# A change to a kernel

A Trainium2 kernel in Tile for eight cores. Each change is traced through the code before it is run; then its result is given, and at the end why.

## The inputs

From the reference program:

~~~python
kernel_name = 'mk_seq_preln_d1_jaxref_r4_43890f'
_drawn_inputs = setup_float32
def setup_float32(seed: int=0):
    np.random.seed(seed)
    _w = jnp.asarray
    def _L0_attn_setup():
        import jax, jax.numpy as jnp
        import numpy as np
        HEADS = 32
        key = jax.random.key(0)
        ks = jax.random.split(key, 5)
        H = 1024
        B, S = (2, 512)
        w_scale = 1.0 / np.sqrt(H)
        return {'x': jax.random.normal(ks[0], (B, S, H), dtype=jnp.float32), 'attn_qkvw': jax.random.normal(ks[1], (H, 3 * H), dtype=jnp.float32) * w_scale, 'attn_qkvb': jax.random.normal(ks[2], (3 * H,), dtype=jnp.float32) * 0.02, 'attn_ow': jax.random.normal(ks[3], (H, H), dtype=jnp.float32) * w_scale, 'attn_ob': jax.random.normal(ks[4], (H,), dtype=jnp.float32) * 0.02}
    _L0_attn_in = _L0_attn_setup()
    def _L0_ffn_setup():
        import jax, jax.numpy as jnp
        import numpy as np
        D = 1024
        F = 2752
        B, S = (4, 512)
        key = jax.random.key(0)
        k_x, k_g, k_u, k_d = jax.random.split(key, 4)
        scale = 0.02
        return {'x': jax.random.normal(k_x, (B, S, D), dtype=jnp.float32), 'W_gate': jax.random.normal(k_g, (F, D), dtype=jnp.float32) * scale, 'W_up': jax.random.normal(k_u, (F, D), dtype=jnp.float32) * scale, 'W_down': jax.random.normal(k_d, (D, F), dtype=jnp.float32) * scale}
    _L0_ffn_in = _L0_ffn_setup()
    _d = {'L0_attn_x': _L0_attn_in['x'], 'L0_attn_attn_qkvw': _L0_attn_in['attn_qkvw'], 'L0_attn_attn_qkvb': _L0_attn_in['attn_qkvb'], 'L0_attn_attn_ow': _L0_attn_in['attn_ow'], 'L0_attn_attn_ob': _L0_attn_in['attn_ob'], 'L0_ffn_W_gate': _L0_ffn_in['W_gate'], 'L0_ffn_W_up': _L0_ffn_in['W_up'], 'L0_ffn_W_down': _L0_ffn_in['W_down']}
    _x0 = _d['L0_attn_x']
    _d['L0_attn_x'] = jax.random.normal(jax.random.fold_in(jax.random.key(0), 1), (2, 1024, 1024), dtype=_x0.dtype)
    del _x0
    return _d
def setup_float32(seed=0):
    import zlib
    import numpy as np
    out = dict(_drawn_inputs(seed))
    spreads = {}
    factors = {'L0_attn_attn_qkvb': 2.756, 'L0_attn_attn_ob': 2.815}
    for name, (base, spread) in spreads.items():
        noise = np.random.default_rng([zlib.crc32(name.encode()), seed]).standard_normal(out[name].shape)
        drawn = base * np.exp(spread * noise) if base else spread * noise
        out[name] = jnp.asarray(drawn.astype(out[name].dtype))
    for name, factor in factors.items():
        out[name] = (out[name] * factor).astype(out[name].dtype)
    return out
def setup_inputs():
    return {k: jnp.asarray(v).astype(jnp.bfloat16) for k, v in setup_float32(0).items()}
~~~

## The kernel

This version passes the check below.

~~~python
import math
import concourse.bass as bass
import concourse.tile as tile
from concourse import mybir
from concourse.libnrt import PhysicalAddress, get_dma_mask_from_physical, logical_to_physical_core_id
from concourse.masks import make_identity
BF = mybir.dt.bfloat16
F32 = mybir.dt.float32
ALU = mybir.AluOpType
ACTF = mybir.ActivationFunctionType
ET = mybir.EngineType
GROUPS = [list(range(8))]
EPS = 1e-5
HD = 32
SCALE = 1.0 / math.sqrt(HD)
FS = 384
BANK = 2048
SAFE = 60.0
def input_shard_spec():
    return {
        "L0_attn_x": ("core_a", None, None),
        "L0_ffn_W_down": (("core_a", "core_b", "hbm"), None),
    }
def f_chunks():
    return [(c // 3, 128 * (c % 3), 128) for c in range(21)] + [(7, 320, 64)]
def mask_to(src_logical, dst_logical):
    return get_dma_mask_from_physical(
        logical_to_physical_core_id(src_logical), logical_to_physical_core_id(dst_logical)
    )
def address(logical):
    return PhysicalAddress.from_phys(logical_to_physical_core_id(logical))
def kernel(tc: tile.TileContext, ins: dict, outs: list) -> None:
    nc = tc.nc
    x = ins["L0_attn_x"]
    qkvw = ins["L0_attn_attn_qkvw"]
    qkvb = ins["L0_attn_attn_qkvb"]
    ow = ins["L0_attn_attn_ow"]
    ob = ins["L0_attn_attn_ob"]
    wg_in = ins["L0_ffn_W_gate"]
    wu_in = ins["L0_ffn_W_up"]
    wd_in = ins["L0_ffn_W_down"]
    out = outs[0]
    fcs = f_chunks()
    with tc.sbuf_pool(name="big", bufs=1) as pool, tc.psum_pool(name="ps", bufs=1) as ps, tc.manual_schedule():
        def T(name, shape, dt, off):
            return pool.tile(shape, dt, name=name, offset=off)
        def PS(name, shape, dt, bank):
            return ps.tile(shape, dt, name=name, offset=bank * BANK)
        U0 = 49152
        XT0, XH0 = U0, U0 + 16384
        junk = T("junk", [128, 1024], BF, U0 + 32768)
        un = T("un", [128, 3, 1024], BF, U0 + 34816)
        gn = T("gn", [128, 3, 1024], BF, U0 + 40960)
        ST0 = U0 + 47104
        B0 = 2 * 49152
        xT = T("xT", [128, 8, 8, 128], BF, B0)
        wqkv = T("wqkv", [128, 3, 8, 256], BF, B0 + 16384)
        gT = T("gT", [128, 3, 8, 128], BF, B0 + 28672)
        uT = T("uT", [128, 3, 8, 128], BF, B0 + 34816)
        obb = T("obb", [128, 1024], BF, B0 + 40960)
        Wo = T("Wo", [128, 8, 1024], BF, B0 + 45056)
        o = B0 + 61440
        ident = T("ident", [128, 128], BF, o); o += 256
        base = T("base", [128, 1], F32, o); o += 32
        qkb = T("qkb", [128, 4], BF, o); o += 32
        bvT = T("bvT", [128, 4, 2], BF, o); o += 32
        RC0 = o; o += 192
        ST2 = o; o += 256
        bones = T("bones", [128, 4], BF, o); o += 32
        nm = T("nm", [128, 4], F32, o); o += 32
        nmb = T("nmb", [128, 4], BF, o); o += 32
        g4 = T("g4", [128, 4], F32, o); o += 32
        g2 = T("g2", [128, 2], F32, o); o += 32
        flag = T("flag", [128, 1], mybir.dt.int32, o); o += 32
        flagb = T("flagb", [128, 1], BF, o); o += 32
        flags = T("flags", [128, 1], mybir.dt.int32, o); o += 32
        ones1 = T("ones1", [128, 128], BF, o); o += 256
        A0 = o
        QT = T("QT", [128, 2, 1024], BF, A0)
        KT = T("KT", [128, 2, 1024], BF, A0 + 4096)
        VA = T("VA", [128, 8, 8, 33], BF, A0 + 8192)
        ctx = {
            "a": T("ctxa", [128, 2, 4, 128], BF, A0 + 12416),
            "b": T("ctxb", [128, 1, 4, 128], BF, A0 + 14464),
            "c": T("ctxc", [128, 1, 4, 128], BF, A0 + 15488),
        }
        blocks = {"a": (0, 1), "b": (0,), "c": (1,)}
        P0 = A0 + 16512
        NP = 3
        Y0 = P0 + 2048 * NP
        y1 = [T(f"y1{q}", [128, 1024], F32, Y0 + 4096 * q) for q in range(2)]
        X2 = T("X2", [128, 8, 256], BF, Y0 + 8192)
        xo = [None, None]
        def load_xo(qh):
            xo[qh] = T(f"xo{qh}", [128, 1024], BF, B0 + 8192 if qh else Y0 + 4096)
            nc.sync.dma_start(out=xo[qh][:], in_=x[0, bass.ds(hsel * 128 + qh * 512, 128), :])
        xt = [T(f"x{t}", [128, 1024], BF, XT0 + 2048 * t) for t in range(8)]
        xsrc = x[0, :, :].rearrange("(t p) d -> t p d", p=128)
        for t in range(4):
            nc.sync.dma_start(out=xt[t][:], in_=xsrc[t])
        pid = nc.sync.partition_id()
        hsel = pid % 4
        def load_w(j):
            nc.sync.dma_start(
                out=wqkv[:, j, :, :],
                in_=qkvw[:, bass.ds(hsel * 256 + 1024 * j, 256)].rearrange("(k p) c -> p k c", p=128),
            )
        nc.vector.memset(base[:], -0.5)
        make_identity(nc, ident[:])
        nc.vector.memset(VA[:, :, :, 32:33], 1.0)
        nc.vector.memset(bones[:], 0.0)
        nc.vector.memset(ones1[0:1, :], 1.0)
        for r in range(4):
            nc.vector.memset(bones[32 * r : 32 * r + 32, r : r + 1], 1.0)
        load_w(1)
        for t in (4, 5):
            nc.sync.dma_start(out=xt[t][:], in_=xsrc[t])
        load_w(0)
        for j in range(2):
            nc.sync.dma_start(
                out=qkb[:, 2 * j : 2 * j + 2],
                in_=qkvb[bass.ds(hsel * 256 + 1024 * j, 256)].rearrange("(c p) -> p c", p=128),
            )
        for t in (6, 7):
            nc.sync.dma_start(out=xt[t][:], in_=xsrc[t])
        load_w(2)
        row0 = nc.s_assert_within(
            pid * FS - (pid // 7) * 320, 0, 2752 - FS, skip_runtime_bounds_check_because="pid <= 7 gives 2368 at most"
        )
        for (wt, src) in ((gn, wg_in), (un, wu_in)):
            nc.sync.dma_start(out=wt[:], in_=src[bass.ds(row0, FS), :].rearrange("(c p) d -> p c d", p=128))
        nc.sync.dma_start(out=Wo[:], in_=ow[:, :].rearrange("(k p) d -> p k d", p=128))
        nc.sync.dma_start(out=obb[:], in_=ob[:].partition_broadcast(128))
        load_xo(0)
        nc.sync.dma_start(out=bvT[:], in_=qkvb[2048:3072].rearrange("(g c p) -> p g c", p=128, c=2))
        mvs = [T(f"mv{t}", [128, 4], F32, ST0 + 96 * t + 64) for t in range(8)]
        def pow_(mv):
            nc.gpsimd.tensor_tensor(mv[:, 3:4], mv[:, 1:2], base[:], op=ALU.pow)
        def stats_dve(t):
            st = T(f"st{t}", [128, 2, 6], F32, ST0 + 96 * t)
            for hh in range(2):
                nc.vector.bn_stats(st[:, hh, :], xt[t][:, hh * 512 : (hh + 1) * 512])
            nc.vector.bn_aggr(mvs[t][:, 0:2], st[:])
            nc.vector.tensor_scalar_add(mvs[t][:, 1:2], mvs[t][:, 1:2], EPS)
            nc.vector.tensor_scalar_mul(mvs[t][:, 2:3], mvs[t][:, 0:1], -1.0)
        xh = [None] * 8
        def norm(t, eng):
            xh[t] = T(f"xh{t}", [128, 1024], BF, XH0 + 2048 * t)
            eng.tensor_scalar(xh[t][:], xt[t][:], mvs[t][:, 2:3], mvs[t][:, 3:4], op0=ALU.add, op1=ALU.mult)
        def tr_x(t, bank, on_act):
            pt = PS("ptx", [128, 8, 128], BF, bank)
            for k in range(8):
                nc.tensor.transpose(pt[:, k, :], xh[t][:, k * 128 : (k + 1) * 128], ident[:])
            (nc.scalar.copy if on_act else nc.vector.tensor_copy)(xT[:, t, :, :], pt[:])
        turn, free_banks = [0], [(2, 5, 7)]
        def qk_mm(pq, j, c, t0, t1):
            for k in range(8):
                nc.tensor.matmul(
                    pq,
                    lhsT=wqkv[:, j, k, c * 128 : (c + 1) * 128],
                    rhs=xT[:, t0 // 128 : t1 // 128, k, :],
                    start=(k == 0),
                    stop=(k == 7),
                )
        def qk_evac(pq, j, c, t0, t1, on_act=False):
            bias = qkb[:, (0 if j else 2) + c : (1 if j else 3) + c]
            if j == 1:
                dst = KT[:, c, t0:t1]
            else:
                dst = QT[:, c, t0:t1].rearrange("p (m a) -> p m a", m=4)
                pq = pq.rearrange("p (a m) -> p m a", m=4)
            if on_act:
                nc.scalar.activation(dst, pq, ACTF.Identity, bias=bias)
            else:
                nc.vector.tensor_scalar_add(dst, pq, bias)
        def fill_bank():
            turn[0] += 1
            return free_banks[0][turn[0] % len(free_banks[0])]
        def qk_half(j, c, u, bank=None):
            pq = PS("pq", [128, 512], F32, fill_bank() if bank is None else bank)
            qk_mm(pq[:, 0:256], j, c, u * 256, u * 256 + 256)
            if j == 1:
                qk_evac(pq[:, 0:256], j, c, u * 256, u * 256 + 256)
            else:
                n, v = divmod(u, 2)
                dst = QT[:, c, n * 512 : (n + 1) * 512].rearrange("p (m a) -> p m a", m=4)[:, :, 64 * v : 64 * v + 64]
                nc.vector.tensor_scalar_add(
                    dst, pq[:, 0:256].rearrange("p (a m) -> p m a", m=4), qkb[:, 2 + c : 3 + c]
                )
        def v_unit(c, t0, bank=None):
            pq = PS("pq", [128, 4, 128], F32, fill_bank() if bank is None else bank)
            for i in range(2):
                for k in range(8):
                    nc.tensor.matmul(
                        pq[:, i, :],
                        lhsT=xT[:, t0 + i, k, :],
                        rhs=wqkv[:, 2, k, c * 128 : (c + 1) * 128],
                        start=(k == 0),
                        stop=(k == 7),
                    )
            nc.vector.tensor_copy(
                VA[:, t0 : t0 + 2, 4 * c : 4 * c + 4, 0:32], pq[:, 0:2, :].rearrange("p t (h d) -> p t h d", d=32)
            )
        def tr_unit(nat, dst, c):
            pt = PS("ptx", [128, 8, 128], BF, fill_bank())
            for k in range(8):
                nc.tensor.transpose(pt[:, k, :], nat[:, c, k * 128 : (k + 1) * 128], ident[:])
            nc.vector.tensor_copy(dst[:, c, :, :], pt[:])
        def keep_warm(n):
            pq = PS("pq", [128, 512], F32, fill_bank())
            nc.tensor.matmul(pq[:, 0:n], lhsT=ident[:], rhs=KT[:, 0, 0:n], start=True, stop=True)
        groups = [
            [(0, 0), (1, 0)],
            [(2, 0), (3, 0)],
            [(4, 0), (5, 0), (6, 0)],
            [(7, 0), (0, 1), (1, 1)],
            [(2, 1), (3, 1), (4, 1)],
            [(5, 1), (6, 1), (7, 1)],
        ]
        accs = {}
        pend = []
        def scores(i):
            g, kb = divmod(i, 8)
            n = len(groups[g])
            s = PS("s", [128, n, 512], F32, 3 * (i % 2))
            for j, (h, qh) in enumerate(groups[g]):
                c, r = divmod(h, 4)
                nc.tensor.matmul(
                    s[:, j, :],
                    lhsT=KT[32 * r : 32 * r + 32, c, kb * 128 : (kb + 1) * 128],
                    rhs=QT[32 * r : 32 * r + 32, c, qh * 512 : (qh + 1) * 512],
                    start=True,
                    stop=True,
                )
            p = T("p", [128, n, 512], BF, P0 + (2048 * (i % 3) if i < 16 else 3072 * (i % 2)))
            nc.scalar.activation(p[:], s[:], ACTF.Exp, scale=SCALE)
            pend.append((g, kb, p))
        def pv():
            g, kb, p = pend.pop(0)
            items = groups[g]
            n = len(items)
            if kb == 0:
                accs[g] = PS("acc", [128, 4, 3, 33], F32, 6)
            acc = accs[g]
            first = True
            for j, (h, qh) in enumerate(items):
                for qb in range(4):
                    nc.tensor.matmul(
                        acc[:, qb, j, :],
                        lhsT=p[:, j, qb * 128 : (qb + 1) * 128],
                        rhs=VA[:, kb, h, :],
                        start=(kb == 0 and first),
                        stop=(kb == 7),
                        skip_group_check=True,
                    )
                    first = False
            if kb == 7:
                rc = T("rc", [128, 4, 3, 1], F32, RC0 + 64 * (g % 2))
                nc.vector.reciprocal(rc[:, :, 0:n], acc[:, :, 0:n, 32:33])
                j = 0
                while j < n:
                    c, r = divmod(items[j][0], 4)
                    qh = items[j][1]
                    e = j + 1
                    while e < n and items[e][1] == qh and items[e][0] // 4 == c:
                        e += 1
                    w = e - j
                    dst = ctx["a"][:, c] if qh == 0 else ctx["bc"[c]][:, 0]
                    nc.vector.tensor_tensor(
                        dst[:, :, 32 * r : 32 * (r + w)].rearrange("p m (h d) -> p m h d", d=32),
                        acc[:, :, j:e, 0:32],
                        rc[:, :, j:e].broadcast_to([128, 4, w, 32]),
                        op=ALU.mult,
                    )
                    j = e
        sqs = {}
        def square(i):
            src = (KT, QT)[i // 2][:, i % 2, :]
            sqs[i] = T("sq", [128, 1024], BF, Y0 + 2048 * (i // 2) + 8192 * (i % 2))
            nc.vector.tensor_tensor(sqs[i][:], src, src, op=ALU.mult)
        def norms(c):
            pn = PS("pn", [128, 512], F32, fill_bank())
            nc.tensor.matmul(pn[:, 64:512], lhsT=ident[:], rhs=KT[:, 0, 64:512], start=True, stop=True)
            for j in range(2):
                for t in range(8):
                    nc.tensor.matmul(
                        pn[:, 32 * j + 4 * t : 32 * j + 4 * t + 4],
                        lhsT=sqs[2 * j + c][:, t * 128 : (t + 1) * 128],
                        rhs=bones[:],
                        start=True,
                        stop=True,
                        skip_group_check=True,
                    )
            nc.vector.reduce_max(
                nm[:, 2 * c : 2 * c + 2], pn[:, 0:64].rearrange("p (j n) -> p j n", j=2), axis=mybir.AxisListType.X
            )
        def unsafe_flag():
            nc.vector.tensor_copy(nmb[:], nm[:])
            pn = PS("pm", [128, 4, 128], F32, fill_bank())
            nc.tensor.matmul(pn[:], lhsT=ident[:], rhs=KT[:, 0, 0:512], start=True, stop=True)
            for i in range(4):
                nc.tensor.matmul(pn[0:1, i, :], lhsT=nmb[:, i : i + 1], rhs=ident[:], start=True, stop=True)
            nc.vector.reduce_max(g4[0:1, :], pn[0:1, :, :], axis=mybir.AxisListType.X)
            nc.vector.tensor_tensor(g2[0:1, :], g4[0:1, 0:3:2], g4[0:1, 1:4:2], op=ALU.mult)
            nc.vector.tensor_tensor(g2[0:1, 0:1], g2[0:1, 0:1], g2[0:1, 1:2], op=ALU.max)
            nc.vector.tensor_scalar(flagb[0:1, :], g2[0:1, 0:1], (SAFE / SCALE) ** 2, None, op0=ALU.is_gt)
            nc.vector.tensor_scalar(flag[0:1, :], g2[0:1, 0:1], (SAFE / SCALE) ** 2, None, op0=ALU.is_gt)
        def flag_everywhere():
            pn = PS("pm", [128, 512], F32, fill_bank())
            for n in (512, 384):
                nc.tensor.matmul(pn[:, 0:n], lhsT=ident[:], rhs=KT[:, 0, 0:n], start=True, stop=True)
            nc.tensor.matmul(pn[:, 0:1], lhsT=ones1[0:1, :], rhs=flagb[0:1, :], start=True, stop=True)
            nc.vector.tensor_copy(flags[:], pn[:, 0:1])
        unsafe = [None]
        def load_flag():
            unsafe[0] = nc.values_load(
                flag[0:1, 0:1], min_val=0, max_val=1,
                skip_runtime_bounds_check_because="a comparison gives 0 or 1",
            )
        side = T("side", [128, 2, 2, 4, 128], BF, B0 + 22528)
        spill = nc.dram_tensor("spill", [2, 128, 2048], BF, kind="Internal")
        def redo():
            qf, kf = (t[:].rearrange("p c t -> p (c t)") for t in (QT, KT))
            vf = VA[:].rearrange("p k h d -> p k (h d)")
            sf = side[:].rearrange("p c q m f -> p (c q m f)")
            with tc.If(unsafe[0] > 0, preferred_fallthrough_block=True, name="redo"):
                nc.sync.dma_start(out=spill[0, :, :], in_=qf)
                nc.sync.dma_start(out=spill[1, :, :], in_=kf)
                with tc.For_i(0, 2) as c, tc.For_i(0, 4) as r:
                    qs = T("qs", [128, 1024], BF, Y0 + 8192)
                    ks = T("ks", [128, 2, 512], BF, Y0)
                    rows = bass.ds(r * 32, 32)
                    nc.sync.dma_start(out=qs[0:32, :], in_=spill[0, rows, bass.ds(c * 1024, 1024)])
                    nc.sync.dma_start(
                        out=ks[0:32].rearrange("p n t -> p (n t)"), in_=spill[1, rows, bass.ds(c * 1024, 1024)]
                    )
                    with tc.For_i(0, 8) as i:
                        s = PS("rs", [128, 2, 512], F32, 3)
                        for n in range(2):
                            nc.tensor.matmul(
                                s[:, n, :],
                                lhsT=qs[0:32, bass.ds(i * 128, 128)],
                                rhs=ks[0:32, n, :],
                                start=True,
                                stop=True,
                            )
                        mx = T("mx", [128, 2], F32, RC0 + 128)
                        nc.vector.reduce_max(mx[:, 0:1], s[:], axis=mybir.AxisListType.XY)
                        nc.vector.tensor_scalar_mul(mx[:, 1:2], mx[:, 0:1], -SCALE)
                        p = T("rp", [128, 1024], BF, B0 + 26624)
                        nc.scalar.activation(
                            p[:], s[:].rearrange("p a b -> p (a b)"), ACTF.Exp, bias=mx[:, 1:2], scale=SCALE
                        )
                        pt = PS("rt", [128, 8, 128], BF, 5)
                        for k in range(8):
                            nc.tensor.transpose(pt[:, k, :], p[:, k * 128 : (k + 1) * 128], ident[:])
                        pT = T("rpT", [128, 8, 128], BF, Y0 + 2048)
                        nc.vector.tensor_copy(pT[:], pt[:])
                        acc = PS("ra", [128, 33], F32, 7)
                        for k in range(8):
                            nc.tensor.matmul(
                                acc[:],
                                lhsT=pT[:, k, :],
                                rhs=vf[:, k, bass.ds(c * 132 + r * 33, 33)],
                                start=(k == 0),
                                stop=(k == 7),
                            )
                        rc = T("rrc", [128, 1], F32, RC0 + 160)
                        nc.vector.reciprocal(rc[:], acc[:, 32:33])
                        nc.vector.tensor_scalar_mul(
                            sf[:, bass.ds(c * 1024 + i * 128 + r * 32, 32)], acc[:, 0:32], rc[:]
                        )
                nc.vector.tensor_copy(ctx["a"][:], side[:, :, 0, :, :])
        def choose(key):
            c = "bc".index(key)
            nc.vector.copy_predicated(
                ctx[key][:, 0].rearrange("p m f -> p (m f)"),
                flags[:].broadcast_to([128, 512]),
                side[:, c, 1, :, :].rearrange("p m f -> p (m f)"),
            )
        crs = {}
        def exchange(key, off):
            src = ctx[key]
            nq = src.shape[1]
            cr = crs[key] = T(f"cr{key}", [128, nq, 4, 128], BF, B0 + off)
            with tc.collective(replica_groups=GROUPS, shared_outs=[cr[:]], sems=1, stream=f"ctx{off}") as cc:
                for arm in tc.SwitchCoreId([ET.Pool], n=128):
                    rank = arm.logical % 8
                    first = arm.logical - rank % 4
                    g = rank % 4
                    for j in range(4):
                        pa = address(first + j)
                        cc.remote_dma(
                            cr[32 * g : 32 * g + 32, :, :, :].rearrange("p q m f -> p (q m f)"),
                            src[32 * j : 32 * j + 32, :, :, :].rearrange("p q m f -> p (q m f)"),
                            remote_sem=cc.sems[0],
                            pid=pa.pnc,
                            routing_id=pa.rid,
                            dma_engine_mask=mask_to(arm.logical, first + j),
                        )
                    total = sum(mask_to(first + j, arm.logical).bit_count() for j in range(4))
                    cc.wait_inc(cc.sems[0], total, acquire=[cr[:]])
        CTs = {}
        xh2 = [None, None]
        mv2 = [None, None]
        st2 = [None, None]
        def add_ob(qh):
            nc.vector.tensor_tensor(xo[qh][:], xo[qh][:], obb[:], op=ALU.add)
        def ct_unit(key, off):
            cr = crs[key]
            cs = blocks[key]
            CTs[key] = T(f"CT{key}", [128, 4, len(cs), 128], BF, B0 + off)
            pt = PS("ptx", [128, 2, 4, 128], BF, fill_bank())
            for i in range(len(cs)):
                for m in range(4):
                    nc.tensor.transpose(pt[:, i, m, :], cr[:, i, m, :], ident[:])
            for i, c in enumerate(cs):
                nc.vector.tensor_tensor(
                    CTs[key][:, :, i, :].rearrange("p g (a m) -> p m g a", m=4),
                    pt[:, i, :, :].rearrange("p m (g a) -> p m g a", g=4),
                    bvT[:, :, c : c + 1].unsqueeze(1).broadcast_to([128, 4, 4, 32]),
                    op=ALU.add,
                )
        def o_unit(key, n, w=512):
            qh = 0 if key == "a" else 1
            cs = blocks[key]
            pq = PS("pq", [128, 512], F32, fill_bank())
            cols = slice(n * w, (n + 1) * w)
            for i, c in enumerate(cs):
                for g in range(4):
                    nc.tensor.matmul(
                        pq[:, 0:w],
                        lhsT=CTs[key][:, g, i, :],
                        rhs=Wo[:, 2 * g + c, cols],
                        start=(i == 0 and g == 0),
                        stop=(i == len(cs) - 1 and g == 3),
                    )
            nc.vector.tensor_tensor(
                y1[qh][:, cols], pq[:, 0:w], (y1[qh] if key == "c" else xo[qh])[:, cols], op=ALU.add
            )
            if key != "b":
                if n == 0:
                    st2[qh] = T(f"st2{qh}", [128, 4, 6], F32, ST2 + 128 * qh)
                nc.vector.bn_stats(st2[qh][:, n, :], y1[qh][:, cols])
        def ln2(qh):
            mv = mv2[qh] = T(f"mv2{qh}", [128, 4], F32, ST2 + 128 * qh + 96)
            nc.vector.bn_aggr(mv[:, 0:2], st2[qh][:, 0 : 2 if qh else 4, :])
            nc.vector.tensor_scalar_add(mv[:, 1:2], mv[:, 1:2], EPS)
            pow_(mv)
        def ln2_norm(qh):
            mv = mv2[qh]
            xh2[qh] = T(f"xh2{qh}", [128, 1024], BF, B0 + 12288 + 2048 * qh)
            for hh in range(2):
                cols = slice(hh * 512, (hh + 1) * 512)
                nc.vector.tensor_scalar(
                    xh2[qh][:, cols], y1[qh][:, cols], mv[:, 0:1], mv[:, 3:4], op0=ALU.subtract, op1=ALU.mult
                )
        def x2_unit(qh):
            pt = PS("ptx", [128, 8, 128], BF, fill_bank())
            for k in range(8):
                nc.tensor.transpose(pt[:, k, :], xh2[qh][:, k * 128 : (k + 1) * 128], ident[:])
            for kh in range(2):
                (nc.vector.tensor_copy if qh == 0 or kh else nc.scalar.copy)(
                    X2[:, kh * 4 : kh * 4 + 4, qh * 128 : (qh + 1) * 128], pt[:, kh * 4 : kh * 4 + 4, :]
                )
        def gather(dst, src):
            with tc.collective(replica_groups=GROUPS, shared_outs=[dst], sems=1) as cc:
                inc = cc.remote_dma_broadcast_einops(dst, src, remote_sem=cc.sems[0], repeat="R p f -> S p R f")
                cc.wait_inc(cc.sems[0], inc, acquire=[dst])
        Ws = [[None] * 3, [None] * 3]
        def gather_gu(i, c):
            W = Ws[i][c] = T(f"W{i}{c}", [128, 8, 8, 128], BF, (0, U0)[i] + 16384 * c)
            gather(W[:].rearrange("p r k f -> p r (k f)"), (gT, uT)[i][:, c, :, :].rearrange("p k f -> p (k f)"))
        def stats_act_sum(t):
            nc.scalar.activation(junk[:], xt[t][:], ACTF.Copy, accum_out=mvs[t][:, 0:1])
            nc.gpsimd.tensor_scalar_mul(mvs[t][:, 2:3], mvs[t][:, 0:1], -1.0 / 1024)
        def stats_act_var(t):
            nc.scalar.activation(junk[:], xt[t][:], ACTF.Square, bias=mvs[t][:, 2:3], accum_out=mvs[t][:, 0:1])
            nc.gpsimd.tensor_scalar(mvs[t][:, 1:2], mvs[t][:, 0:1], 1.0 / 1024, EPS, op0=ALU.mult, op1=ALU.add)
        def warm_up(n):
            pw = PS("warm", [128, 128], F32, 0)
            for _ in range(n):
                nc.tensor.matmul(pw[:], lhsT=ident[:], rhs=ident[:], start=True, stop=True)
        warm_up(54)
        stats_dve(0)
        stats_act_sum(1)
        pow_(mvs[0])
        stats_act_var(1)
        stats_dve(2)
        pow_(mvs[1])
        norm(0, nc.vector)
        stats_act_sum(3)
        pow_(mvs[2])
        norm(1, nc.vector)
        norm(2, nc.vector)
        stats_act_var(3)
        pow_(mvs[3])
        tr_x(0, 1, False)
        tr_x(1, 2, True)
        warm_up(6)
        tr_x(2, 3, True)
        norm(3, nc.vector)
        stats_dve(4)
        pow_(mvs[4])
        norm(4, nc.gpsimd)
        warm_up(6)
        tr_x(3, 4, True)
        q0 = PS("pq", [128, 512], F32, 6)
        k0 = [PS("pq", [128, 256], F32, b) for b in (7, 5)]
        qk_mm(q0[:, 0:256], 0, 0, 0, 256)
        qk_mm(k0[0][:], 1, 0, 0, 256)
        qk_mm(q0[:, 256:512], 0, 0, 256, 512)
        qk_evac(k0[0][:], 1, 0, 0, 256, on_act=True)
        qk_evac(q0[:], 0, 0, 0, 512, on_act=True)
        qk_mm(k0[1][:], 1, 0, 256, 512)
        qk_evac(k0[1][:], 1, 0, 256, 512, on_act=True)
        stats_dve(5)
        pow_(mvs[5])
        norm(5, nc.gpsimd)
        stats_dve(6)
        pow_(mvs[6])
        def trw(i):
            nat, dst = ((gn, gT), (un, uT))[i // 3]
            tr_unit(nat, dst, i % 3)
        def load_dn():
            nonlocal dn
            dn = T("dn", [128, 2816], BF, B0 + 16384)
            nc.vector.memset(dn[:, 2752:2816], 0.0)
            nc.sync.dma_start(out=dn[:, 0:2752], in_=wd_in[:, :])
        def qk(j, c, u, bank=None):
            return lambda: qk_half(j, c, u, bank)
        def v(c, t0, bank=None):
            return lambda: v_unit(c, t0, bank)
        def o_(key, n, w=512):
            return lambda: o_unit(key, n, w)
        before = {
            0: [v(0, 0), lambda: stats_dve(7), lambda: pow_(mvs[7]), lambda: norm(6, nc.vector)],
            1: [v(0, 2), lambda: norm(7, nc.vector)],
            2: [lambda: tr_x(4, 2, True), lambda: tr_x(5, 5, False)],
            3: [lambda: tr_x(6, 7, False)],
            4: [v(0, 4, 7)],
            5: [v(0, 6, 2)],
            6: [lambda: trw(0), lambda: gather_gu(0, 0)],
            7: [qk(0, 1, 0)],
            8: [lambda: trw(3), lambda: gather_gu(1, 0)],
            9: [qk(0, 1, 1)],
            10: [qk(1, 1, 0), lambda: square(0)],
            11: [v(1, 0)],
            12: [qk(1, 1, 1)],
            13: [v(1, 2)],
            14: [qk(1, 1, 2)],
            15: [v(1, 4)],
            17: [qk(1, 1, 3)],
            18: [v(1, 6)],
            19: [qk(0, 0, 2), lambda: square(1)],
            20: [lambda: trw(1), lambda: gather_gu(0, 1)],
            21: [qk(0, 0, 3)],
            22: [lambda: add_ob(0), lambda: keep_warm(256), lambda: square(2)],
            23: [lambda: trw(4)],
            24: [qk(0, 1, 2)],
            25: [lambda: norms(0)],
            26: [qk(0, 1, 3), lambda: square(3)],
            27: [lambda: trw(2)],
            28: [lambda: norms(1)],
            29: [unsafe_flag, lambda: nc.vector.memset(side[:], 0.0)],
            32: [lambda: trw(5), load_flag],
            33: [lambda: keep_warm(512), lambda: keep_warm(256), redo],
            34: [flag_everywhere],
            36: [lambda: ct_unit("a", 4096)],
            37: [lambda: keep_warm(512), lambda: add_ob(1)],
            38: [o_("a", 0, 256)],
            39: [o_("a", 1, 256)],
            40: [o_("a", 2, 256)],
            41: [o_("a", 3, 256)],
            42: [lambda: keep_warm(512), lambda: ln2(0)],
            44: [lambda: ct_unit("b", 6144), lambda: ln2_norm(0)],
            45: [o_("b", 0)],
            46: [lambda: x2_unit(0)],
            47: [o_("b", 1)],
        }
        for i in range(8, 48):
            before.setdefault(i, [lambda: keep_warm(512)])
        after = {
            3: [qk(1, 0, 2, 5), lambda: tr_x(7, 2, True)],
            4: [qk(1, 0, 3, 5)],
            29: [lambda: load_xo(1), load_dn],
            33: [lambda: exchange("a", 43008)],
            40: [lambda: choose("b"), lambda: exchange("b", 2048)],
            42: [lambda: gather_gu(1, 1)],
        }
        dn = None
        for i in range(48):
            if i == 16:
                free_banks[0] = (7,)
            scores(i)
            for f in before.get(i, ()):
                f()
            if i == 16:
                pv()
            if i > 1:
                pv()
            for f in after.get(i, ()):
                f()
        hT = T("hT", [128, 22, 256], BF, A0)
        SG0 = A0 + 12416
        cnt = [0]
        def gu(ci, t0, t1):
            r, f0, w = fcs[ci]
            n = t1 - t0
            pg = PS("pg", [128, 2, 256], F32, cnt[0] % 4)
            sg = T("sg", [128, 256], BF, SG0 + 512 * (cnt[0] % 2))
            cnt[0] += 1
            if w == 64:
                lo, hi = slice(0, 64), slice(64, 128)
                for k in range(8):
                    for gi, rows in enumerate((lo, hi)):
                        nc.tensor.matmul(
                            pg[rows, 0, 0:n],
                            lhsT=Ws[gi][f0 // 128][:, r, k, f0 % 128 : f0 % 128 + w],
                            rhs=X2[:, k, t0:t1],
                            start=(k == 0),
                            stop=(k == 7),
                            skip_group_check=True,
                        )
                nc.scalar.activation(sg[hi, 0:n], pg[lo, 0, 0:n], ACTF.Silu)
                nc.vector.tensor_tensor(hT[lo, ci, t0:t1], sg[hi, 0:n], pg[hi, 0, 0:n], op=ALU.mult)
                return
            for gi in range(2):
                for k in range(8):
                    nc.tensor.matmul(
                        pg[:, gi, 0:n],
                        lhsT=Ws[gi][f0 // 128][:, r, k, :],
                        rhs=X2[:, k, t0:t1],
                        start=(k == 0),
                        stop=(k == 7),
                    )
            nc.scalar.activation(sg[:, 0:n], pg[:, 0, 0:n], ACTF.Silu)
            nc.vector.tensor_tensor(hT[:, ci, t0:t1], sg[:, 0:n], pg[:, 1, 0:n], op=ALU.mult)
        order = sorted(range(22), key=lambda ci: (fcs[ci][1] // 128, ci))
        gu(order[0], 0, 128)
        pv()
        free_banks[0] = (6, 7)
        choose("c")
        exchange("c", 3072)
        gather_gu(0, 2)
        gather_gu(1, 2)
        E = 13
        for ci in order[1:5]:
            gu(ci, 0, 128)
        ct_unit("c", 7168)
        gu(order[5], 0, 128)
        o_unit("c", 0)
        o_unit("c", 1)
        ln2(1)
        ln2_norm(1)
        gu(order[6], 0, 128)
        dT = T("dT", [128, 22, 128], BF, P0)
        nc.vector.memset(hT[64:128, 21, :], 0.0)
        for c0 in range(0, 22, 4):
            pt = PS("ptd", [128, 4, 128], BF, 4 + c0 // 4 % 4)
            m = min(4, 22 - c0)
            for i in range(m):
                f0 = (c0 + i) * 128
                nc.tensor.transpose(pt[:, i, :], dn[:, f0 : f0 + 128], ident[:])
            nc.scalar.copy(dT[:, c0 : c0 + m, :], pt[:, 0:m, :])
        for ci in order[7 : E - 1]:
            gu(ci, 0, 128)
        x2_unit(1)
        gu(order[E - 1], 0, 128)
        Wd = T("Wd", [128, 8, 22, 128], BF, B0)
        gather(Wd[:].rearrange("p r k f -> p r (k f)"), dT[:].rearrange("p k f -> p (k f)"))
        for ci in order[E:]:
            gu(ci, 0, 256)
        for ci in order[:E]:
            gu(ci, 128, 256)
        pieces = [(0, 0, (512,)), (0, 512, (256, 256)), (1, 0, (256, 256)), (1, 512, (256,)), (1, 768, (128, 128))]
        gaths, off = [], 0
        for i, (tb, c0, ws) in enumerate(pieces):
            gaths.append(T(f"gath{i}", [128, 8, sum(ws)], BF, off))
            off += 16 * sum(ws)
        own = T("own", [128, 2, 16], BF, P0)
        nc.vector.memset(own[:], 0.0)
        with tc.collective(
            replica_groups=GROUPS, shared_outs=[g[:] for g in gaths] + [own[:]], sems=len(pieces)
        ) as cc:
            bank = 0
            for i, (tb, c0, ws) in enumerate(pieces):
                w0 = 0
                for w in ws:
                    cols = slice(w0, w0 + w)
                    fin = gaths[i][:, 0, cols]
                    po = PS("po", [128, 512], F32, 4 + bank % 4)
                    bank += 1
                    for ci, (r, f0, fw) in enumerate(fcs):
                        nc.tensor.matmul(
                            po[:, 0:w],
                            lhsT=hT[:, ci, tb * 128 : (tb + 1) * 128],
                            rhs=Wd[:, (c0 + w0) // 128 : (c0 + w0 + w) // 128, ci, :],
                            start=(ci == 0),
                            stop=(ci == 21),
                        )
                    nc.vector.tensor_tensor(fin, po[:, 0:w], y1[tb][:, c0 + w0 : c0 + w0 + w], op=ALU.add)
                    w0 += w
                    for arm in tc.SwitchCoreId([ET.Pool, ET.SP, ET.Activation], n=128):
                        rank = arm.logical % 8
                        root = arm.logical - rank
                        pa = address(root)
                        if rank:
                            cc.remote_dma(
                                gaths[i][:, rank, cols],
                                fin,
                                remote_sem=cc.sems[i],
                                pid=pa.pnc,
                                routing_id=pa.rid,
                                dma_engine_mask=mask_to(arm.logical, root),
                            )
                            continue
                        total = len(ws) * sum(mask_to(root + r, root).bit_count() for r in range(1, 8))
                        if i == 0:
                            cc.remote_dma(
                                own[:, 1, :],
                                own[:, 0, :],
                                remote_sem=cc.sems[i],
                                pid=pa.pnc,
                                routing_id=pa.rid,
                                dma_engine_mask=mask_to(root, root),
                            )
                            total += mask_to(root, root).bit_count()
                        if w0 < sum(ws):
                            continue
                        cc.wait_inc(cc.sems[i], total, acquire=[gaths[i][:]])
                        for b in range(2):
                            (nc.sync, nc.scalar)[b].dma_start(
                                out=out[b, tb * 512 : (tb + 1) * 512, c0 : c0 + w0].rearrange("(g j) d -> j g d", g=4),
                                in_=gaths[i][:, 4 * b : 4 * b + 4, :],
                            )
~~~

## The check

Each version is built for the chip and then run in the instruction-level simulator with its race detector on. The run must end, and the outputs must be finite and agree with the reference within bounds. A version can fail by a data race, a semaphore race, a deadlock, NaN or inf, wrong values, a read of memory that it has not written, or a refusal by the build. The simulator fills memory that was never written with NaN and refuses most reads of bytes that still belong to an earlier tile. Tile gives a tile its slot at its first write; tiles of one tag take their slots in the order in which the code first writes them, while other ready work may be reordered; a deadlock over slots is found when the kernel is built. The race detector takes semaphore waits and drains, with what follows from them, as order. Queue order serves between TensorE's matmuls and transposes, except in the row-tile case below; on another engine it does not order a compute instruction's write after an earlier compute instruction's read, whatever the distance. It also counts as data races, when nothing orders them, two engines on one PSUM bank and 32-partition quadrant, reads included; two matmuls from different row tiles of one tiling mode into one bank and quadrant; and two Pool instructions in which different Q7 cores both read or both write the same 16 partitions, the cores being counted from each operand's start partition. A wait on an engine's compute instruction covers its earlier compute instructions. Most reads of SBUF or PSUM bytes last written under another tensor's name are refused, padding included.

## Change 1, to the kernel above

~~~diff
--- before.py
+++ after.py
@@ -55,8 +55,8 @@
         B0 = 2 * 49152
         xT = T("xT", [128, 8, 8, 128], BF, B0)
         wqkv = T("wqkv", [128, 3, 8, 256], BF, B0 + 16384)
-        gT = T("gT", [128, 3, 8, 128], BF, B0 + 28672)
-        uT = T("uT", [128, 3, 8, 128], BF, B0 + 34816)
+        gT = [T(f"gT{c}", [128, 8, 128], BF, B0 + 28672 + 2048 * c) for c in range(3)]
+        uT = [T(f"uT{c}", [128, 8, 128], BF, B0 + 34816 + 2048 * c) for c in range(3)]
         obb = T("obb", [128, 1024], BF, B0 + 40960)
         Wo = T("Wo", [128, 8, 1024], BF, B0 + 45056)
         o = B0 + 61440
@@ -205,7 +205,7 @@
             pt = PS("ptx", [128, 8, 128], BF, fill_bank())
             for k in range(8):
                 nc.tensor.transpose(pt[:, k, :], nat[:, c, k * 128 : (k + 1) * 128], ident[:])
-            nc.vector.tensor_copy(dst[:, c, :, :], pt[:])
+            nc.vector.tensor_copy(dst[c][:], pt[:])
         def keep_warm(n):
             pq = PS("pq", [128, 512], F32, fill_bank())
             nc.tensor.matmul(pq[:, 0:n], lhsT=ident[:], rhs=KT[:, 0, 0:n], start=True, stop=True)
@@ -470,7 +470,7 @@
         Ws = [[None] * 3, [None] * 3]
         def gather_gu(i, c):
             W = Ws[i][c] = T(f"W{i}{c}", [128, 8, 8, 128], BF, (0, U0)[i] + 16384 * c)
-            gather(W[:].rearrange("p r k f -> p r (k f)"), (gT, uT)[i][:, c, :, :].rearrange("p k f -> p (k f)"))
+            gather(W[:].rearrange("p r k f -> p r (k f)"), (gT, uT)[i][c][:].rearrange("p k f -> p (k f)"))
         def stats_act_sum(t):
             nc.scalar.activation(junk[:], xt[t][:], ACTF.Copy, accum_out=mvs[t][:, 0:1])
             nc.gpsimd.tensor_scalar_mul(mvs[t][:, 2:3], mvs[t][:, 0:1], -1.0 / 1024)
@@ -527,6 +527,13 @@
             dn = T("dn", [128, 2816], BF, B0 + 16384)
             nc.vector.memset(dn[:, 2752:2816], 0.0)
             nc.sync.dma_start(out=dn[:, 0:2752], in_=wd_in[:, :])
+        dtmp = [T(f"dtmp{t}", [128, 8, 128], BF, B0 + off) for t, off in enumerate((28672, 30720, 10240))]
+        def tr_dn(t):
+            pt = PS("ptx", [128, 8, 128], BF, fill_bank())
+            m = min(8, 22 - 8 * t)
+            for i in range(m):
+                nc.tensor.transpose(pt[:, i, :], dn[:, (8 * t + i) * 128 : (8 * t + i + 1) * 128], ident[:])
+            nc.vector.tensor_copy(dtmp[t][:, 0:m, :], pt[:, 0:m, :])
         def qk(j, c, u, bank=None):
             return lambda: qk_half(j, c, u, bank)
         def v(c, t0, bank=None):
@@ -567,7 +574,9 @@
             33: [lambda: keep_warm(512), lambda: keep_warm(256), redo],
             34: [flag_everywhere],
             36: [lambda: ct_unit("a", 4096)],
-            37: [lambda: keep_warm(512), lambda: add_ob(1)],
+            35: [lambda: tr_dn(0)],
+            37: [lambda: tr_dn(1), lambda: add_ob(1)],
+            43: [lambda: tr_dn(2)],
             38: [o_("a", 0, 256)],
             39: [o_("a", 1, 256)],
             40: [o_("a", 2, 256)],
@@ -656,13 +665,8 @@
         gu(order[6], 0, 128)
         dT = T("dT", [128, 22, 128], BF, P0)
         nc.vector.memset(hT[64:128, 21, :], 0.0)
-        for c0 in range(0, 22, 4):
-            pt = PS("ptd", [128, 4, 128], BF, 4 + c0 // 4 % 4)
-            m = min(4, 22 - c0)
-            for i in range(m):
-                f0 = (c0 + i) * 128
-                nc.tensor.transpose(pt[:, i, :], dn[:, f0 : f0 + 128], ident[:])
-            nc.scalar.copy(dT[:, c0 : c0 + m, :], pt[:, 0:m, :])
+        for t, (tmp, m) in enumerate(zip(dtmp, (8, 8, 6))):
+            nc.scalar.copy(dT[:, 8 * t : 8 * t + m, :], tmp[:, 0:m, :])
         for ci in order[7 : E - 1]:
             gu(ci, 0, 128)
         x2_unit(1)
~~~

### Trace

1. The diff, hunk by hunk.
- Hunk 1: `gT` and `uT` each become three tiles of 2048 bytes at the same offsets: `gT0` B0+28672, `gT1` B0+30720, `gT2` B0+32768, `uT0..2` B0+34816, 36864, 38912.
- Hunk 2: `tr_unit` copies into `dst[c][:]`.
- Hunk 3: `gather_gu` reads `(gT, uT)[i][c][:]`.
- Hunk 4: new tiles `dtmp0` B0+28672, `dtmp1` B0+30720, `dtmp2` B0+10240, 2048 bytes each; `tr_dn(t)` transposes `dn` into a `fill_bank()` bank and copies to `dtmp[t]`.
- Hunk 5: `tr_dn(0)` at trip 35, `tr_dn(1)` at 37 in place of `keep_warm(512)`, `tr_dn(2)` at 43; trips 35 and 43 lose their default `keep_warm(512)`.
- Hunk 6: the `ptd` transposes in banks 4 to 7 go; three ScalarE copies fill `dT` from `dtmp`.

2. Hunks 1 to 3, shapes. [128, 8, 128] bf16 is 8·128·2 = 2048 bytes, the size of one old slice. `trw(i)` maps i = 0, 1, 2 to `gT0..2` and 3, 4, 5 to `uT0..2`. The rearrange "p k f -> p (k f)" still sees three dims. Addresses and values are as before.

3. Is each new tile written before its gather reads it?
- `gT0`: written trip 6, gathered trip 6.
- `uT0`: written and gathered trip 8.
- `gT1`: written and gathered trip 20.
- `uT1`: written trip 23, gathered in `after[42]`.
- `gT2`: written trip 27, gathered after the loop.
- `uT2`: written trip 32, gathered after the loop.
Each read follows a write under the same name.

4. Do the `dtmp` tiles cover live data? `dtmp0` spans 28672–30720, exactly `gT0`, whose only read is at trip 6; its write is at trip 35. `dtmp1` spans 30720–32768, exactly `gT1`, last read at trip 20 and overwritten at trip 37. `gT2` starts at 32768 and is untouched, which matters because it is read only after the loop. The redo tile `rp` at B0+26624 holds 2048 bytes and ends at 28672; `side` spans 22528–26624. Neither reaches `dtmp0`.

5. `dtmp2` at 10240–12288 lies inside `xT` (0–16384; block t = 5). The last reads of `xT` are `qk(0, 1, 3)` at trip 26; `v(1, 4)` reads block 5 at trip 15, and `qk(0, 1, 2)` at trip 24. Neighbours inside the old `xT` range: `crb` 2048–3072, `crc` 3072–4096, `CTa` 4096–6144, `CTb` 6144–7168, `CTc` 7168–8192, `xo1` 8192–10240, `xh20` 12288–14336, `xh21` 14336–16384. The range 10240–12288 is the one gap, and `dtmp2` fills it exactly. `xo1` and `xh2` already take over `xT` bytes by offset, and the VectorE copy at trip 43 waits on transposes that follow the `xT` matmuls in TensorE order, which the check accepts on full-row matmuls.

6. Is the write to `dtmp0`/`dtmp1` ordered after the gather's read of `gT0`/`gT1`? That read is the source side of `remote_dma_broadcast_einops`; the line `cc.wait_inc(cc.sems[0], inc, acquire=[dst])` names only the destination. How the collective reports that its source has been read is not in the printed lines. What is printed: the gather is traced as a reader of `gT0`, and a later tile at the same offset is given its bytes at its first write, after the readers of the earlier tile. The passing code depends on this for DMA sources too: `own` at P0 is memset over `dT`, the source of the last gather, and `Wd` at B0–B0+45056 covers `gT2`, `uT1` and `uT2`. Splitting `gT` is what lets `gT0` and `gT1` end early while `gT2` lives. Every core also receives its own broadcast, so the full count in `wait_inc` includes the core's own send to itself. This remains the least closed point, but no printed line shows an unordered pair.

7. `tr_dn` by hand. `dn` is [128, 2816] at 16384–22016, written in `after[29]`: memset on columns 2752:2816, DMA on 0:2752.
- t = 0: m = 8, columns 0:1024.
- t = 1: m = 8, columns 1024:2048.
- t = 2: m = min(8, 6) = 6, columns 2048:2816; the last block 2688:2816 ends on the tile's edge and includes the zeroed tail.
All reads come after trip 29 and fall on written bytes. For t = 2 both the copy out of `pt` and the later read use 0:6 only, so blocks 6 and 7 of `dtmp2` are never read.

8. PSUM bank. From trip 16 `free_banks[0] = (7,)`, so `fill_bank()` returns 7 whatever `turn` holds. `pt` is 8·128·2 = 2048 bytes, one bank. Scores use banks 0–2 and 3–5, `acc` bank 6. Bank 7 users in order: trip 34 `pm`, 35 `ptx`, 36 `ct_unit`, 37 `ptx`, 38–41 `o_unit`, 42 `keep_warm`, 43 `ptx`, 44 `ct_unit`. Each is a new tile at that offset, written by TensorE and read by VectorE, the form of `tr_unit`. The Trainium skill, "PSUM — Partial Sum Buffer", states that a 2-byte transpose never accumulates and clears only the written-bits of its own bank, so the open group in bank 6 keeps its bits. Runs of 128 elements are even and word-aligned. Trip 35 comes after the `redo` block at trip 33, which used banks 3–5 and 7.

9. The count `turn[0]`. Trips 35, 37 and 43 each still call `fill_bank()` once, so the parity used with `(6, 7)` after the loop does not move.

10. Neighbours on VectorE. At trip 37 the copy precedes `add_ob(1)` on `xo1`, a different range. At trip 43 it sits between `ln2(0)` and trip 44's work, which writes `CTb` and `xh20`; the ranges are disjoint. The copy has one PSUM input and a bf16 SBUF output, both legal.

11. Hunk 6. `dT` at P0 is written by ScalarE as before: blocks 0:8, 8:16, 16:22, all 22 covered, block ci holding the transpose of `dn` columns 128·ci onward, as in the old loop. The copy of bf16 values through one more SBUF tile is exact. The previous owner of those bytes is `p`, read by the last `pv()`; the takeover is by the same engine and tile as before. The removed block carried waits on banks 4 to 7. Afterwards bank 7 passes from `o_unit("c")` to `x2_unit(1)`, and `po` tiles take banks 4–7 from the last score tile, `pq` and `ptx`, each at its own first write.

12. Does anything overwrite `dtmp` before the copies? Between trip 35 and hunk 6 the writes in B0 are `crb`, `crc`, the `CT` tiles and `xh2`, none overlapping. `Wd` covers all three `dtmp` ranges, but its gather reads `dT`, which those copies write. Remote cores write into this core's `Wd`; as a shared output it takes over from `dtmp` as it previously did from `dn`, `gT` and `uT`. No cycle arises: `dtmp0` waits for a gather from trip 6, which waits on nothing later.

13. Weighing. Offsets are exact, indices cover all 22 blocks, banks and parity are unchanged. The riskiest new access is `nc.vector.tensor_copy(dtmp[t][:, 0:m, :], ...)` over the gather sources `gT0` and `gT1`; it is closed by the split `gT = [T(f"gT{c}", ...)]`, which ends those tiles at trips 6 and 20. A data race there is possible but not shown. The forecast is a pass.

Verdict before the run: it passes the check (chance of passing: 80 in 100).

### Result

The version passed the check.

## Why change 1 passed

A near version deadlocked:

~~~text
concourse.bass_interp.DeadlockException: Deadlock detected!
Tile dtmp0_388 (needed by I-2162, InstTensorCopy from kernel.py::536) is waiting for a slot of tag 'offset=126976 bytes=2048 bufs=1 align_bytes=32' of pool 'big' (bufs=1); live tiles on the bytes of that tag's free slots: gT_107.
Tile ptx_2182 (needed by I-2183, InstMatmult from kernel.py::416) is waiting for a slot of tag 'offset=14336 bytes=2048 bufs=1 align_bytes=32' of pool 'ps' (bufs=1); all of that tag's slots are held by ptx_2153.
If the tiles on a line above must be live at the same time, raise bufs= for their tag or give some of them another tag.
[cut]
~~~

From that version to this one:

~~~diff
--- before.py
+++ after.py
@@ -56,6 +56,6 @@
         xT = T("xT", [128, 8, 8, 128], BF, B0)
         wqkv = T("wqkv", [128, 3, 8, 256], BF, B0 + 16384)
-        gT = T("gT", [128, 3, 8, 128], BF, B0 + 28672)
-        uT = T("uT", [128, 3, 8, 128], BF, B0 + 34816)
+        gT = [T(f"gT{c}", [128, 8, 128], BF, B0 + 28672 + 2048 * c) for c in range(3)]
+        uT = [T(f"uT{c}", [128, 8, 128], BF, B0 + 34816 + 2048 * c) for c in range(3)]
         obb = T("obb", [128, 1024], BF, B0 + 40960)
         Wo = T("Wo", [128, 8, 1024], BF, B0 + 45056)
@@ -206,5 +206,5 @@
             for k in range(8):
                 nc.tensor.transpose(pt[:, k, :], nat[:, c, k * 128 : (k + 1) * 128], ident[:])
-            nc.vector.tensor_copy(dst[:, c, :, :], pt[:])
+            nc.vector.tensor_copy(dst[c][:], pt[:])
         def keep_warm(n):
             pq = PS("pq", [128, 512], F32, fill_bank())
@@ -471,5 +471,5 @@
         def gather_gu(i, c):
             W = Ws[i][c] = T(f"W{i}{c}", [128, 8, 8, 128], BF, (0, U0)[i] + 16384 * c)
-            gather(W[:].rearrange("p r k f -> p r (k f)"), (gT, uT)[i][:, c, :, :].rearrange("p k f -> p (k f)"))
+            gather(W[:].rearrange("p r k f -> p r (k f)"), (gT, uT)[i][c][:].rearrange("p k f -> p (k f)"))
         def stats_act_sum(t):
             nc.scalar.activation(junk[:], xt[t][:], ACTF.Copy, accum_out=mvs[t][:, 0:1])
~~~

The weak spot is the reuse of the gate-weight bytes. `dtmp0` sits at B0+28672 = 126976 and `dtmp1` at B0+30720, written at trips 35 and 37. The deciding rule comes from the message: a tile placed by offset gets its bytes only when no live tile covers them, and a tile lives until its last access.

In the near version `gT` was one tile of 6144 bytes (28672–34816), last read by `gather_gu(0, 2)` after the loop. The message shows `dtmp0_388`, needed by I-2162, waiting at `offset=126976` on `gT_107`. That copy, `nc.vector.tensor_copy(dtmp[t][:, 0:m, :], pt[:, 0:m, :])`, is the last reader of its `ptx` tile in bank 7 (7·2048 = 14336), likely `ptx_2153`. The bank is therefore never freed for `ptx_2182`, needed at line 416, the transpose in `ct_unit`; the next such call is `ct_unit("a", 4096)` at trip 36. Under the manual schedule the releasing gather stands behind that work, which closes the cycle; the cut message does not print this last link.

The line `gT = [T(f"gT{c}", ...) for c in range(3)]` breaks it. `gT0` ends with its gather at trip 6 and `gT1` at trip 20, while `gT2` starts at 32768, past `dtmp1`. Splitting `uT` (34816–40960) touches no `dtmp` range; a version without that split is not run. The simulator pass settles nothing about the chip.

The trace in hindsight. Steps 4 and 6 decided it: `gT0` and `gT1` end at trips 6 and 20, and `gT2` starts at 32768. Three steps hold small errors that do not touch the verdict. Step 5 calls 10240–12288 the one gap in the old `xT` range, but 0–2048 is also free until `Wd`. Step 8 says VectorE reads every tile in bank 7, but nothing reads the `keep_warm` tile. Step 12 leaves out the write of `add_ob(1)` to `xo1` at trip 37, which overlaps no `dtmp` range. Step 6 rightly credited the split with ending `gT0` and `gT1` early, but steps 6 and 13 named only a data race as the risk at those writes; the near version shows that the unsplit tile deadlocks over the slot. Step 6 rested on collective lines that are not printed, and its support from `wait_inc` was a guess: here `cc.wait_inc` names only the destination in `acquire=`. The result settles that doubt for the simulator: no race was reported on the writes to `dtmp0` and `dtmp1` over the gather sources.

To carry over. When a new tile is placed by offset over part of an older tile, find the last access of the whole older tile, not of the overlapped slice. If that access is traced after the new tile's first write and depends on work behind it, the slot wait deadlocks; splitting the older tile helps where the pieces under the new tile have their last access early enough, as `gT0` and `gT1` do here.
